# A change to a kernel

A Trainium2 kernel in raw Bass. Each change is traced through the code before it is run; then its result is given, and at the end why.

## The reference

~~~python
import numpy as np
import jax
import jax.numpy as jnp
def _softmax(x, axis=-1):
    return jax.nn.softmax(x, axis=axis)
def _gelu(x):
    return jax.nn.gelu(x, approximate=True)
def _silu(x):
    return jax.nn.silu(x)
def _sigmoid(x):
    return jax.nn.sigmoid(x)
def _layernorm(x, axis=-1, eps=1e-05):
    m = jnp.mean(x, axis=axis, keepdims=True)
    v = jnp.var(x, axis=axis, keepdims=True)
    return (x - m) / jnp.sqrt(v + eps)
def _scatter_add(tgt, idx, src, axis=0):
    return tgt.at[idx].add(src)
def _segment_sum(src, seg, n):
    return jax.ops.segment_sum(src, seg, n)
kernel_name = 'mk_gnn_ffn_d1_gnn_r16_15f1ed'
def setup_inputs(seed: int=0):
    np.random.seed(seed)
    _w = jnp.asarray
    def _rec_inputs():
        import jax
        import jax.numpy as jnp
        _gk = jax.random.key(seed)
        x = -0.0003713 + 1 * jax.random.normal(jax.random.fold_in(_gk, 1), (3125, 256), jnp.float32)
        src = jax.random.randint(jax.random.fold_in(_gk, 2), (50000,), 0, 3125, jnp.int32)
        dst = jnp.minimum((3125 * jax.random.uniform(jax.random.fold_in(_gk, 3), (50000,)) ** 2.0).astype(jnp.int32), 49999)
        _o = jnp.argsort(dst, stable=True)
        src = src[_o]
        dst = dst[_o]
        return (x, src, dst)
    x, src, dst = _rec_inputs()
    def _L0_gnn_setup():
        import jax, jax.numpy as jnp
        import numpy as np
        N = 3125
        E = 12500
        H = 8
        C = 256
        IN = 256
        NEG_SLOPE = 0.2
        EPS = 1e-16
        key = jax.random.key(seed)
        k1, k2, k3, k4, k5, k6 = jax.random.split(key, 6)
        glorot = lambda k, shape, fan: jax.random.normal(k, shape, jnp.float32) * np.sqrt(2.0 / fan)
        x = jax.random.normal(k1, (N, IN), jnp.float32)
        edge_index = jax.random.randint(k2, (2, E), 0, N, jnp.int32)
        W = glorot(k3, (IN, H * C), IN + H * C)
        att_src = glorot(k4, (H, C), C)
        att_dst = glorot(k5, (H, C), C)
        bias = jnp.zeros((C,), jnp.float32)
        return {'x': x, 'edge_index': edge_index, 'W': W, 'att_src': att_src, 'att_dst': att_dst, 'bias': bias}
    _L0_gnn_all = _L0_gnn_setup()
    _L0_gnn_in = {k: v for k, v in _L0_gnn_all.items() if k in ('W', 'att_src', 'att_dst', 'bias')}
    del _L0_gnn_all
    def _L0_ffn_setup():
        import jax, jax.numpy as jnp
        import numpy as np
        NUM_EXPERTS = 8
        TOP_K = 2
        B, S, D = (8, 512, 256)
        def _moe(tokens, router_w, w1, b1, w2, b2):
            N = tokens.shape[0]
            E = router_w.shape[0]
            logits = tokens.astype(jnp.float32) @ router_w.astype(jnp.float32).T
            probs = jax.nn.softmax(logits, axis=-1)
            rw, re = jax.lax.top_k(probs, TOP_K)
            if TOP_K > 1:
                rw = rw / jnp.maximum(rw.sum(-1, keepdims=True), 1e-12)
            rw = rw.astype(tokens.dtype)
            combine = jnp.zeros((N, E), tokens.dtype).at[jnp.arange(N)[:, None], re].set(rw)
            out = tokens
            for e in range(E):
                h = jax.nn.gelu(tokens @ w1[e] + b1[e], approximate=False)
                y = h @ w2[e] + b2[e]
                out = out + combine[:, e:e + 1] * y
            return out
        key = jax.random.key(seed)
        ks = jax.random.split(key, 4)
        scale = 1.0 / np.sqrt(D).astype(np.float32)
        return {'input_embeddings': jax.random.normal(ks[0], (B, S, D), jnp.float32), 'router_w': jax.random.normal(ks[1], (NUM_EXPERTS, D), jnp.float32) * scale, 'w1': jax.random.normal(ks[2], (NUM_EXPERTS, D, D), jnp.float32) * scale, 'b1': jnp.zeros((NUM_EXPERTS, D), jnp.float32), 'w2': jax.random.normal(ks[3], (NUM_EXPERTS, D, D), jnp.float32) * scale, 'b2': jnp.zeros((NUM_EXPERTS, D), jnp.float32)}
    _L0_ffn_all = _L0_ffn_setup()
    _L0_ffn_in = {k: v for k, v in _L0_ffn_all.items() if k in ('router_w', 'w1', 'b1', 'w2', 'b2')}
    del _L0_ffn_all
    return {'x': x, 'src': src, 'dst': dst, 'L0_gnn_W': _L0_gnn_in['W'], 'L0_gnn_att_src': _L0_gnn_in['att_src'], 'L0_gnn_att_dst': _L0_gnn_in['att_dst'], 'L0_gnn_bias': _L0_gnn_in['bias'], 'L0_ffn_router_w': _L0_ffn_in['router_w'], 'L0_ffn_w1': _L0_ffn_in['w1'], 'L0_ffn_b1': _L0_ffn_in['b1'], 'L0_ffn_w2': _L0_ffn_in['w2'], 'L0_ffn_b2': _L0_ffn_in['b2']}
def reference(x, src, dst, L0_gnn_W, L0_gnn_att_src, L0_gnn_att_dst, L0_gnn_bias, L0_ffn_router_w, L0_ffn_w1, L0_ffn_b1, L0_ffn_w2, L0_ffn_b2):
    import jax
    import jax.numpy as jnp
    def _L0_gnn_ref(x, edge_index, W, att_src, att_dst, bias):
        import jax, jax.numpy as jnp
        import numpy as np
        N = 3125
        E = 12500
        H = 8
        C = 256
        IN = 256
        NEG_SLOPE = 0.2
        EPS = 1e-16
        h = (x @ W).reshape(N, H, C)
        a_src = jnp.einsum('nhc,hc->nh', h, att_src)
        a_dst = jnp.einsum('nhc,hc->nh', h, att_dst)
        src, dst = (edge_index[0], edge_index[1])
        e = jax.nn.leaky_relu(a_src[src] + a_dst[dst], NEG_SLOPE)
        m = jax.ops.segment_max(e, dst, num_segments=N)
        e = jnp.exp(e - m[dst])
        denom = jax.ops.segment_sum(e, dst, num_segments=N)
        alpha = e / (denom[dst] + EPS)
        msg = h[src] * alpha[:, :, None]
        out = jax.ops.segment_sum(msg, dst, num_segments=N)
        return out.mean(axis=1) + bias
    def _L0_ffn_ref(input_embeddings, router_w, w1, b1, w2, b2):
        import jax, jax.numpy as jnp
        import numpy as np
        NUM_EXPERTS = 8
        TOP_K = 2
        B, S, D = (8, 512, 256)
        def _moe(tokens, router_w, w1, b1, w2, b2):
            N = tokens.shape[0]
            E = router_w.shape[0]
            logits = tokens.astype(jnp.float32) @ router_w.astype(jnp.float32).T
            probs = jax.nn.softmax(logits, axis=-1)
            rw, re = jax.lax.top_k(probs, TOP_K)
            if TOP_K > 1:
                rw = rw / jnp.maximum(rw.sum(-1, keepdims=True), 1e-12)
            rw = rw.astype(tokens.dtype)
            combine = jnp.zeros((N, E), tokens.dtype).at[jnp.arange(N)[:, None], re].set(rw)
            out = tokens
            for e in range(E):
                h = jax.nn.gelu(tokens @ w1[e] + b1[e], approximate=False)
                y = h @ w2[e] + b2[e]
                out = out + combine[:, e:e + 1] * y
            return out
        b, s, d = input_embeddings.shape
        tokens = input_embeddings.reshape(b * s, d)
        return _moe(tokens, router_w, w1, b1, w2, b2).reshape(b, s, d)
    edge_index = jnp.stack([src, dst])
    x = x + _L0_gnn_ref(_layernorm(x, axis=-1), edge_index, L0_gnn_W, L0_gnn_att_src, L0_gnn_att_dst, L0_gnn_bias)
    x = x + _L0_ffn_ref(_layernorm(x, axis=-1)[None], L0_ffn_router_w, L0_ffn_w1, L0_ffn_b1, L0_ffn_w2, L0_ffn_b2)[0]
    return x
_drawn_inputs = setup_inputs
def setup_inputs(seed=0):
    import zlib
    import numpy as np
    out = dict(_drawn_inputs(seed))
    spreads = {'L0_gnn_bias': (0.0, 0.1), 'L0_ffn_b1': (0.0, 0.327), 'L0_ffn_b2': (0.0, 0.1)}
    factors = {'L0_gnn_att_dst': 3.394}
    for name, (base, spread) in spreads.items():
        noise = np.random.default_rng([zlib.crc32(name.encode()), seed]).standard_normal(out[name].shape)
        drawn = base * np.exp(spread * noise) if base else spread * noise
        out[name] = jnp.asarray(drawn.astype(out[name].dtype))
    for name, factor in factors.items():
        out[name] = (out[name] * factor).astype(out[name].dtype)
    return out
~~~

## The kernel

This version passes the check below. Parts that the changes do not touch are left out, as marked.

~~~python
from contextlib import ExitStack
import concourse.bass as bass
from concourse import mybir
F32 = mybir.dt.float32
I32 = mybir.dt.int32
U8 = mybir.dt.uint8
ALU = mybir.AluOpType
ACT = mybir.ActivationFunctionType
AX_X = mybir.AxisListType.X
P = 128
BIG = 1e30
LN_EPS = 1e-5
SOFTMAX_EPS = 1e-16
NEG_SLOPE = 0.2
RSQRT_MAGIC = float(0x5F3759DF)
NEWTON_STEPS = 3
EXP_LOW = -87.0
LOG2E = 1.4426950408889634
ROUND = 12582912.0
EXP2_COEF = [1.53533621e-04, 1.33988746e-03, 9.61843736e-03, 5.55033247e-02, 2.40226479e-01, 6.93147203e-01]
CHUNKS = 16
BLK = 128
GROUP_KB = 3
GROUP_PLAN = ((3, 16),) * 6 + ((2, 16),) * 3 + ((1, 8),)
QUAD = 4
ITER = 16
HOME = 32
UNIT = 2
SPREAD = 20
OVER = SPREAD - UNIT
SLOTS = HOME + OVER
ACC_RING = 3
SPREAD_RING = 8
TURN_BLOCKS = 4
TURNED_BANKS = (2, 4, 5, 6)
FIRST_GATHERS = 32
UNROLL = 5
NORM_ENDS = (5, 10, 15, 20, 24, 25)
TN_RING = 10
RAW_RING = 3
AGG_RING = 3
EARLY = 2
XS_RING = 4
Y_RING = 4
OUT_RING = 8
def gat_moe_kernel(nc, x, src, dst, W, att_src, att_dst, gnn_bias, router_w, w1, b1, w2, b2, out):
    N, D = x.shape
    E = src.shape[0]
    H, C = att_src.shape
    NX = router_w.shape[0]
    TILES = -(-N // P)
    FULL = N // P
    LAST = N - FULL * P
    NB = -(-E // (BLK * 2 * QUAD)) * 2 * QUAD
    EP = NB * BLK
    TURN_ROWS = NB // TURN_BLOCKS
    RUN = TURN_BLOCKS * BLK
    TURN_LAST = E - (TURN_ROWS - 1) * RUN
    HOMES = P // HOME
    LAST_WHOLE = LAST // 16 * 16
    TURN_WHOLE = TURN_ROWS // 16 * 16
    NS = TILES * HOMES
    GB = CHUNKS * GROUP_KB
    ROOM = 2 * GB
    GROUPS = len(GROUP_PLAN)
    WHOLE = sum(kb == GROUP_KB for kb, _ in GROUP_PLAN)
    SHORT = GROUP_PLAN[WHOLE][0] * GROUP_PLAN[WHOLE][1]
    first_of = [sum(kb * ch for kb, ch in GROUP_PLAN[:g]) for g in range(GROUPS + 1)]
    LAST_BLOCKS = first_of[GROUPS] - first_of[GROUPS - 1]
    GL = GROUP_KB * BLK
    ITERS = -(-NB // ITER)
    PIECES = 2 * CHUNKS + 1
# ... lines 73 to 79 left out
    BANK = 512 // (UNIT * H)
    MAX_PLACE = (ACC_RING - 1) * BANK + HOME // UNIT - 1
    assert MAX_PLACE < 128 and UNIT == 2 and BANK == 32 and NS < 128
    ROW = D + H
    OVER_AT = HOME * H
    DUMMY_AT = SLOTS * H
    HOME_COLS = 2 * SLOTS * H
    node_table = nc.dram_tensor("node_table", [TILES * P, ROW], F32).ap()
    score_table = nc.dram_tensor("score_table", [TILES * P, H], F32).ap()
    starts_table = nc.dram_tensor("starts_table", [EP + TILES * P, H], F32).ap()
    dst_table = nc.dram_tensor("dst_table", [EP], I32).ap()
    agg_table = nc.dram_tensor("agg_table", [NS, P, HOME_COLS], F32).ap()
    CAP = TILES * P + P
    JOBS = 2 * N // P + NX
    SLOT_ROWS = NX * CAP + P
    SLOT = D + 2
    slot_table = nc.dram_tensor("slot_table", [SLOT_ROWS + 2 * P, SLOT], F32).ap()
    pick_table = nc.dram_tensor("pick_table", [2 * CAP + JOBS * P, D], F32).ap()
    with ExitStack() as ctx:
        def sb(name, shape, dt=F32):
            return ctx.enter_context(nc.sbuf_tensor(name, shape, dt))
        def sem(name):
            return ctx.enter_context(nc.semaphore(name))
        RING = ROOM * ROW
# ... lines 104 to 121 left out
        AGG = 2 * H * P
        RAW = HOMES * HOME_COLS
# ... lines 124 to 140 left out
        ybuf = [ring[:, o + j * D:o + (j + 1) * D] for j in range(Y_RING)]
        o += Y_RING * D
        w1_now = [ring[:, o + j * 2 * D:o + (j + 1) * 2 * D].rearrange("p (k n) -> p k n", k=2) for j in range(2)]
# ... lines 144 to 147 left out
        SCAN = GL + 5
        NSCAN = 11
        STAGE = HOME_COLS
# ... lines 151 to 177 left out
        ARENA = o
# ... lines 179 to 181 left out
        w1_sb = expert_w[:, 0, :].rearrange("p (e k n) -> p e k n", e=NX, k=2)
# ... lines 183 to 187 left out
        b2_bc = arena[:, o:o + NX * D].rearrange("p (e n) -> p e n", e=NX)
# ... lines 189 to 197 left out
        hot_room = sb("hot", [BLK, GB * SPREAD])
# ... lines 199 to 275 left out
        first_code = sb("first_code", [P, TILES])
        rev_ids = sb("rev_ids", [P, NX])
        slot_base = sb("slot_base", [P, NX])
        slots = sb("slots", [P, 2, TILES], I32)
        tokens = sb("tokens", [P, TILES])
        row_ids = sb("row_ids", [P, 2])
        in_last = sb("in_last", [P, 1])
        beyond = sb("beyond", [P, 2])
        before_me = sb("before_me", [P, P])
        ones_sq = sb("ones_sq", [P, P])
        counts = sb("counts", [P, NX])
        counts_i = sb("counts_i", [P, NX], I32)
        list_ends = sb("list_ends", [P, NX])
        job_ids = sb("job_ids", [P, JOBS])
        job_rev = sb("job_rev", [P, JOBS])
        job_tmp = sb("job_tmp", [P, 3, JOBS])
        job_expert = sb("job_expert", [1, JOBS], I32)
        job_row = sb("job_row", [1, JOBS], I32)
        fill_row = sb("fill_row", [1, NX], I32)
        job_keep = sb("job_keep", [P, JOBS], I32)
        job_trash = sb("job_trash", [P, JOBS], I32)
        dest_wide = sb("dest_wide", [P, NX])
        dest_big = sb("dest_big", [P, JOBS])
        dest_f = sb("dest_f", [P, 2])
        dest_i = sb("dest_i", [P, 2], I32)
        dest = [sb(f"dest{j}", [P, 1], I32) for j in range(Y_RING)]
        banks = ctx.enter_context(nc.psum_tensor("banks", [P, 8, 512], F32))
        bank = [banks[:, j, :] for j in range(8)]
        xsT_bank = [bank[0], bank[1]]
        h_bank = [bank[2], bank[3]]
        y_bank = [bank[4], bank[5]]
        columns = banks[:, :, :].rearrange("p (k b) n -> p k (b n)", k=2)
        turn_bank, piece_bank = bank[3], bank[7]
# ... lines 309 to 360 left out
        w1_ready, xs_turned, xsT_ready, up_done, h_ready, down_done, y_ready = (
            sem("w1_ready"), sem("xs_turned"), sem("xsT_ready"), sem("up_done"), sem("h_ready"), sem("down_done"),
            sem("y_ready"))
        y_sent = [sem(f"y_sent{j}") for j in range(Y_RING)]
        picked_in = [sem(f"picked_in{j}") for j in range(OUT_RING)]
        out_ready, out_stored = sem("out_ready"), sem("out_stored")
        def proj_bank(t):
            return (3, 7)[t] if t < 2 else (t - 2) % 4
        block_rows = dst_table.rearrange("(b j) -> b j", j=BLK)
        def kb_of(g):
            return GROUP_PLAN[g][0]
        def chunks_of(g):
            return GROUP_PLAN[g][1]
        def blocks_of(g):
            return chunks_of(g) * kb_of(g)
        def got_of(g):
            return g % 2 if g < GROUPS - 2 else g - GROUPS + 4
        def got_by(g):
            return 16 * sum(blocks_of(i) for i in range(g + 1) if got_of(i) == got_of(g))
        block = ctx.enter_context(nc.Block())
        @block.sync
        def _(sp):
# ... lines 383 to 460 left out
            def load_nodes(i):
                t0, t1 = i * UNROLL, min(FULL, (i + 1) * UNROLL)
                sp.dma_start(x_all[:, t0:t1, :], x[t0 * P:t1 * P, :].rearrange("(t p) d -> p t d", p=P))\
                    .then_inc(in_nodes[i], 16)
# ... lines 465 to 470 left out
            for t in range(2, TILES):
# ... lines 472 to 479 left out
                elif t - 6 < NX:
                    e = t - 6
                    sp.dma_start(w1_sb[:, e, :, :], w1[e].rearrange("(k p) n -> p k n", p=P)).then_inc(in_weights, 16)
                    sp.dma_start(w2_sb[:, e, :, :], w2[e].rearrange("(k p) n -> p k n", p=P)).then_inc(in_weights, 16)
                elif t - 6 == NX:
# ... lines 485 to 490 left out
            for j in range(JOBS):
                at = sp.value_load(job_row[0:1, j:j + 1], min_val=0, max_val=SLOT_ROWS - P)
                if j >= XS_RING:
                    sp.wait_ge(xs_turned, j - XS_RING + 1)
                    sp.wait_ge(y_ready, j - XS_RING + 1)
                sp.dma_start(xs[j % XS_RING], slot_table[bass.ds(at, P), :]).then_inc(xs_in[j % XS_RING], 16)
            for j in range(Y_RING):
                sp.wait_ge(y_sent[j], 16 * ((JOBS - j + Y_RING - 1) // Y_RING))
            picks = pick_table[0:2 * CAP, :].rearrange("(n k) d -> n (k d)", k=2)
            def store_out(t):
                sp.wait_ge(out_ready, t + 1)
                n = min(P, N - t * P)
                sp.dma_start(out[t * P:t * P + n, :], x_all[0:n, t, :]).then_inc(out_stored, 16)
# ... lines 504 to 513 left out
        def _(pool):
            count = [0]
            def link(ins):
                count[0] += 1
                ins.then_inc(pool_chain, 1)
                pool.wait_ge(pool_chain, count[0])
# ... lines 520 to 562 left out
            def gather(g, first, last):
                for s in range(first, last):
                    if g >= 2 and s % QUAD == 0:
                        pool.wait_ge(block_done, first_of[g] - ROOM + s + QUAD + 1)
                    b = first_of[g] + s
                    pool.indirect_dma_start(rows[:, b % ROOM, :], None, node_table,
                                            bass.IndirectOffsetOnAxis(idx[:, b:b + 1], 0)).then_inc(got[got_of(g)], 16)
            def far_blocks(g):
                pool.wait_ge(alpha_ready, g + 1)
                for i in range(first_of[g] // ITER, -(-first_of[g + 1] // ITER)):
                    is_far = pool.value_load(far[0:1, i:i + 1], min_val=0, max_val=2 * NS)
                    with pool.If(is_far > 0):
                        before_i = pool.value_load(far_before[0:1, i:i + 1], min_val=0, max_val=NB)
                        with pool.Fori(0, min(ITER, NB - i * ITER) // 2) as s:
                            for j in range(2):
# ... lines 578 to 584 left out
                                before = pool.value_load(extra_before[0:1, bass.ds(b, 1)], min_val=0, max_val=NB + NS)
                                at = pool.value_load(home[0:1, bass.ds(b, 1)], min_val=0, max_val=NS - 1)
                                with pool.If(more > 0):
                                    with pool.Fori(0, more) as d:
# ... lines 589 to 591 left out
                                        to = pool.snap((at + d) % NS)
                                        pool.tensor_tensor(extra_rel[:, :], dst_far[:, bass.ds(b, 1)],
                                                           home_at[0:BLK, bass.ds(to, 1)], ALU.subtract)\
                                            .then_inc(extra_rel_ready, 1)
                                        pool.wait_ge(extra_rel_ready, n + 1)
                                        pool.tensor_tensor(extra_hot[:, 0, :], ids[0:BLK, :],
                                                           extra_rel[:, 0:1].to_broadcast([BLK, HOME]),
                                                           ALU.subtract).then_inc(extra_rel_ready2, 1)
                                        pool.wait_ge(extra_rel_ready2, n + 1)
                                        pool.sem_inc(pool_mark, 1)
                                        pool.tensor_single_scalar(extra_hot[:, 0, :], extra_hot[:, 0, :], 0.0,
                                                                  op=ALU.is_equal).then_inc(extra_hot_ready, 1)
                                        pool.wait_ge(extra_hot_ready, n + 1)
                                        pool.tensor_tensor(
                                            extra[:, bass.ds(n % 2, 1), :].rearrange("p o (d h) -> p o d h", h=H),
                                            extra_hot[:, :, :].unsqueeze(3).to_broadcast([BLK, 1, HOME, H]),
                                            alpha[:, bass.ds(b, 1), :].unsqueeze(2).to_broadcast([BLK, 1, HOME, H]),
                                            ALU.mult).then_inc(extra_ready, 1)
            pool.sem_inc(extra_ready, 1)
# ... lines 611 to 646 left out
                for t in range(t0, t0 + tiles):
                    pool.wait_ge(tn_ready, t + 1)
                    pool.tensor_copy(tn[t % TN_RING][:, D:D + 1], tokens[:, t:t + 1]).then_inc(pool_mark, 1)
                    pool.tensor_tensor(x_all[:, t, :], x_all[:, t, :], tn[t % TN_RING][:, 0:D], ALU.add).then_inc(base_ready, 1)
                pool.wait_ge(slots_ready, q + 1)
                for t in range(t0, t0 + tiles):
                    pool.tensor_copy(tn[t % TN_RING][:, D + 1:D + 2], first_code[:, t:t + 1]).then_inc(base_ready, 1)
                for t in range(t0, t0 + tiles):
                    pool.wait_ge(base_ready, 2 * t0 + tiles + (t - t0) + 1)
                    for k in range(2):
                        pool.indirect_dma_start(slot_table, bass.IndirectOffsetOnAxis(slots[:, k, t:t + 1], 0),
                                                tn[t % TN_RING], None).then_inc(sent[t % TN_RING], 16)
            for j in range(JOBS):
                pool.wait_ge(y_ready, j + 1)
                pool.indirect_dma_start(pick_table, bass.IndirectOffsetOnAxis(dest[j % Y_RING][:, :], 0),
                                        ybuf[j % Y_RING], None).then_inc(y_sent[j % Y_RING], 16)
        @block.tensor
        def _(pe):
            pe.sem_inc(block_done, 1)
            pe.sem_inc(extra_done, 2)
            pe.sem_inc(far_done, 2)
            pe.wait_ge(consts_ready, 1)
            pe.wait_ge(edges_ready, 1)
            for a in (1, 0):
                for r in range(TURN_BLOCKS):
                    m = pe.transpose(bank[a][:, r * TURN_ROWS:(r + 1) * TURN_ROWS], edges_f[:, a, r * BLK:(r + 1) * BLK],
                                     ident[0:TURN_ROWS, 0:TURN_ROWS])
            m.then_inc(edgesT_done, 1)
            pe.wait_ge(dst_ready, 1)
            pe.matmul(bank[7][:, 0:NB], ones_row[0:1, :], dst_far[0:1, :], start=True, stop=True).then_inc(first_bc_done, 1)
            pe.matmul(bank[3][0:1, 0:NB], ident[:, BLK - 1:BLK], dst_far[:, :], start=True, stop=True).then_inc(last_row_done, 1)
# ... lines 678 to 714 left out
            def add_block(at, lhs, weights):
                for k in range(2):
                    m = pe.matmul(columns[:, k, bass.ds(at * (UNIT * H), SPREAD * H)], lhs[:, k * P:(k + 1) * P], weights,
                                  start=False, stop=True, skip_group_check=True)
                return m
            def blocks(it, slot, parity, quads):
                is_far = pe.value_load(far[0:1, bass.ds(it, 1)], min_val=0, max_val=2 * NS)
                with pe.If(is_far < 1):
                    for q in quads:
                        word = pe.value_load(words[0:1, bass.ds(it * (ITER // QUAD) + q, 1)], min_val=0, max_val=2 ** 31 - 1)
                        at_homes = pe.value_load(home_words[0:1, bass.ds(it * (ITER // QUAD) + q, 1)], min_val=0, max_val=2 ** 31 - 1)
                        mid = pe.snap((at_homes // 256) % 128 + 1)
                        last = pe.snap((at_homes // 256 ** 3) % 128 + 1)
# ... lines 728 to 763 left out
            def turn_scores(g, kb):
                pe.wait_ge(e_ready, g + 1)
                for k in range(kb):
                    m = pe.transpose(turn_bank[:, k * BLK:(k + 1) * BLK], edge_e[:, k, :], ident[:, :])
                m.then_inc(eT_done, 1)
            def gather_pieces(g, chunks):
                pe.wait_ge(pieces_ready, g + 1)
                pe.matmul(piece_bank[0:H, 0:6 * CHUNKS], head_sel[0:H * chunks, :], piece_in[0:H * chunks, :, :],
                          start=True, stop=True).then_inc(pieces_done, 1)
            def return_pieces(g):
                pe.wait_ge(fac_ready, g + 1)
                pe.matmul(piece_bank[:, 128:128 + PIECES], head_selT[:, :], piece_f[:, :], start=True, stop=True)
                pe.matmul(piece_bank[:, 192:192 + H], ones8[:, :], fac_diag[:, :], start=True, stop=True).then_inc(fac_done, 1)
            def turn_alpha(g, kb):
                pe.wait_ge(alpha_scan, g + 1)
                for k in range(kb):
                    m = pe.transpose(turn_bank[:, k * P:(k + 1) * P], buf_X[:, k * BLK:(k + 1) * BLK], ident[:, :])
                m.then_inc(alphaT_done, 1)
# ... lines 782 to 829 left out
            def turn_tn(t):
                pe.wait_ge(tn_ready, t + 1)
                if t >= 2:
                    pe.wait_ge(tT_ready, t - 1)
                for k in range(2):
                    m = pe.transpose(bank[4 + t % 2][:, k * P:(k + 1) * P],
                                     tn[t % TN_RING][:, k * P:(k + 1) * P], ident[:, :])
                m.then_inc(tr_done, 1)
            def router(s, t):
                pe.wait_ge(tT_ready, t + 1)
                if s == 0 and t > 0:
                    pe.wait_ge(logits_read, t // UNROLL)
                for k in range(2):
                    m = pe.matmul(bank[6][:, s * NX:(s + 1) * NX], tT[t % 2][:, k, :], router_sb[:, k, :],
                                  start=(k == 0), stop=(k == 1))
                m.then_inc(logit_done, 1)
            def positions(q):
                pe.wait_ge(taken_ready, q + 1)
                pe.matmul(bank[7][:, 0:UNROLL * NX], before_me[:, :], pick_tmp[:, :, :], start=True, stop=False)
                pe.matmul(bank[7][:, 0:UNROLL * NX], ones_sq[:, :], taken[:, q * UNROLL:(q + 1) * UNROLL, :],
                          start=False, stop=True).then_inc(pos_done, 1)
            def turn_and_route(t):
                turn_tn(t)
                if t % UNROLL:
                    router((t - 1) % UNROLL, t - 1)
                if t % UNROLL == UNROLL - 1:
                    router(t % UNROLL, t)
# ... lines 857 to 871 left out
            def turn_xs(j):
                pe.wait_ge(xs_in[j % XS_RING], 16 * (j // XS_RING + 1))
                if j >= 2:
                    pe.wait_ge(xsT_ready, j - 1)
                for k in range(2):
                    m = pe.transpose(xsT_bank[j % 2][:, k * P:(k + 1) * P], xs[j % XS_RING][:, k * P:(k + 1) * P], ident[:, :])
                m.then_inc(xs_turned, 1)
            def up(j):
                pe.wait_ge(w1_ready, j + 1)
                pe.wait_ge(xsT_ready, j + 1)
                if j >= 2:
                    pe.wait_ge(h_ready, j - 1)
                for f in range(2):
                    for k in range(2):
                        m = pe.matmul(h_bank[j % 2][:, f * P:(f + 1) * P],
                                      w1_now[j % 2][:, k, f * P:(f + 1) * P],
                                      xsT[j % 2][:, k, :], start=(k == 0), stop=(k == 1))
                m.then_inc(up_done, 1)
            def down(j):
                e = pe.value_load(job_expert[0:1, j:j + 1], min_val=0, max_val=NX - 1)
                pe.wait_ge(h_ready, j + 1)
                if j >= 2:
                    pe.wait_ge(y_ready, j - 1)
                for f in range(2):
                    m = pe.matmul(y_bank[j % 2][:, 0:D], h_sb[j % 2][:, f, :],
                                  w2_sb[:, bass.ds(e, 1), f, :].rearrange("p e n -> p (e n)"),
                                  start=(f == 0), stop=(f == 1))
                m.then_inc(down_done, 1)
# ... lines 900 to 912 left out
        def _(act):
# ... lines 914 to 920 left out
            def count_blocks(n):
                if n >= 2:
                    act.wait_ge(blocks_counted, n - 1)
                act.activation(count_junk[n % 2], bank[7][:, 0:NB], ACT.Sign, bias=node_half[:, n:n + 1], scale=-1.0,
                               accum_out=counted[:, n:n + 1]).then_inc(blocks_counted, 1)
# ... lines 926 to 945 left out
            for r in range(ACC_RING):
                act.copy(bank[r], zeros[:, 0:1].to_broadcast([P, 512]))
                act.copy(bank[r + 4], zeros[:, 0:1].to_broadcast([P, 512])).then_inc(acc_free, 1)
            def marks(v):
                return [act.value_load(row[0:1, v:v + 1], min_val=low, max_val=high)
                        for row, low, high in ((blocks_to, 1, NB + 1), (extras_to, 2, NB + NS + 2), (need, 1, GROUPS))]
            now = marks(0)
            for v in range(NS):
# ... lines 954 to 967 left out
                act.wait_ge(drained, 2 * v + 2)
                act.copy(views[1], zeros[:, 0:1].to_broadcast([P, SLOTS * H])).then_inc(acc_free, 1)
                act.dma_start(agg_table[v], stage[j]).then_inc(stage_out[j], 16)
            act.wait_ge(in_small, 16 * 5)
            def own_part(t):
                act.wait_ge(raw_in[t % RAW_RING], 16 * (t // RAW_RING + 1))
                if t >= AGG_RING:
                    act.wait_ge(proj_done, t - AGG_RING + 1)
                elif t == 2:
                    for j in range(ACC_RING):
                        act.wait_ge(stage_out[j], 16 * ((NS - j + ACC_RING - 1) // ACC_RING))
                to = aggt[t % AGG_RING].rearrange("p (k h) (v n) -> p k h v n", k=2, n=HOME)
                for k in range(2):
                    a = act.copy(to[:, k, :, :, OVER:HOME],
                                 raw[t % RAW_RING][:, :, k, OVER:HOME, :].rearrange("p v n h -> p h v n"))
                a.then_inc(agg_own, 1)
            def copy_tT(t):
                act.wait_ge(tr_done, t + 1)
                act.copy(tT[t % 2][:, :, :], bank[4 + t % 2][:, 0:D].rearrange("p (k n) -> p k n", k=2)).then_inc(tT_ready, 1)
            def exps(q):
                act.wait_ge(shift_ready, q + 1)
                act.activation(logits[:, :, :], logits[:, :, :], ACT.Exp).then_inc(exp_ready, 1)
# ... lines 990 to 1005 left out
            for e in range(NX):
                at = act.value_load(fill_row[0:1, e:e + 1], min_val=0, max_val=NX * CAP - P)
                act.dma_start(slot_table[bass.ds(at, P), :], zero_rows[:, :]).then_inc(filled, 16)
            act.dma_start(slot_table[NX * CAP:NX * CAP + P, :], zero_rows[:, :]).then_inc(filled, 16)
            act.wait_ge(jobs_ready, 1)
            def copy_xsT(j):
                act.wait_ge(xs_turned, j + 1)
                if j >= 2:
                    act.wait_ge(up_done, j - 1)
                act.copy(xsT[j % 2][:, :, :], xsT_bank[j % 2][:, 0:D].rearrange("p (k n) -> p k n", k=2)).then_inc(xsT_ready, 1)
            def gelus(j):
                e = act.value_load(job_expert[0:1, j:j + 1], min_val=0, max_val=NX - 1)
                act.wait_ge(up_done, j + 1)
                if j >= 2:
                    act.wait_ge(down_done, j - 1)
                for f in range(2):
                    g = act.activation(h_sb[j % 2][:, f, :], h_bank[j % 2][:, f * P:(f + 1) * P], ACT.Gelu,
                                       bias=b1_sb[:, bass.ds(e, 1), f:f + 1].rearrange("p e n -> p (e n)"))
                g.then_inc(h_ready, 1)
# ... lines 1025 to 1031 left out
        def _(dve):
            count = [0]
            def link(ins):
                count[0] += 1
                ins.then_inc(dve_chain, 1)
                dve.wait_ge(dve_chain, count[0])
            def inv_sqrt(chained, y, var, t, half_v):
                chained(dve.tensor_scalar(half_v, var, LN_EPS, None, ALU.add))
                chained(dve.tensor_single_scalar(t.bitcast(I32), half_v.bitcast(I32), 1, op=ALU.arith_shift_right))
                chained(dve.tensor_scalar(y.bitcast(I32), t.bitcast(I32), -1.0, RSQRT_MAGIC, ALU.mult, ALU.add))
                chained(dve.tensor_scalar(half_v, half_v, -0.5, None, ALU.mult))
                for _ in range(NEWTON_STEPS):
                    chained(dve.tensor_tensor(t, y, y, ALU.mult))
                    chained(dve.tensor_tensor(t, t, half_v, ALU.mult))
                    chained(dve.scalar_tensor_tensor(y, t, 1.5, y, ALU.add, ALU.mult))
            def exp(to, x, u, n, r, q):
                link(dve.tensor_scalar(r, x, LOG2E, EXP_LOW * LOG2E, ALU.mult, ALU.max))
                link(dve.tensor_scalar(u, r, ROUND, None, ALU.add))
                link(dve.tensor_scalar(n, u, ROUND, None, ALU.subtract))
                link(dve.tensor_tensor(r, r, n, ALU.subtract))
                link(dve.tensor_scalar(u.bitcast(I32), n, 127.0, 2.0 ** 23, ALU.add, ALU.mult))
                link(dve.tensor_scalar(q, r, EXP2_COEF[0], None, ALU.mult))
                for c in EXP2_COEF[1:]:
                    link(dve.scalar_tensor_tensor(q, q, c, r, ALU.add, ALU.mult))
                link(dve.scalar_tensor_tensor(to, q, 1.0, u, ALU.add, ALU.mult))
# ... lines 1057 to 1232 left out
            def flags(g):
# ... lines 1234 to 1236 left out
                dve.wait_ge(in_scan[g % 2], 16 * (2 if g == 0 else g // 2 + 1 + (g % 2 == 0) + (g == GROUPS - 1)))
                dve.tensor_tensor(keep[:, 0:n + 1], line[:, 0:n + 1], line[:, 1:n + 2], ALU.is_equal).then_inc(scan_read, 1)
                dve.wait_ge(scan_read, g + 1)
                link(dve.tensor_scalar(reset[:, 0:n + 1], keep[:, 0:n + 1], 1.0, BIG, ALU.subtract, ALU.mult))
# ... lines 1241 to 1252 left out
            def scores(g):
                kb, nb = kb_of(g), blocks_of(g)
                slot = first_of[g] % ROOM
                dve.wait_ge(got[got_of(g)], got_by(g))
                link(dve.tensor_tensor(edge_z[:, 0:nb, :], rows[:, slot:slot + nb, D:ROW], score_d[:, first_of[g]:first_of[g + 1], :],
                                       ALU.add))
                z = edge_z[:, 0:nb, :].rearrange("p (c k) h -> p k c h", k=kb)
                for k in range(kb):
                    link(dve.scalar_tensor_tensor(edge_e[:, k, 0:H * chunks_of(g)].rearrange("p (c h) -> p c h", h=H), z[:, k, :, :], NEG_SLOPE,
                                                  z[:, k, :, :], ALU.mult, ALU.max))
                dve.sem_inc(e_ready, 1)
            def local_softmax(g):
                n = kb_of(g) * BLK
                F, M, X, U, V, R, Q = (b[:, 0:n] for b in (buf_F, buf_M, buf_X, buf_U, buf_N, buf_R, buf_Q))
# ... lines 1267 to 1278 left out
                dve.tensor_tensor(piece_in[:, :, :], chunk_sel[:, :].unsqueeze(1).to_broadcast([P, 6, CHUNKS]),
                                  ends[:, :].unsqueeze(2).to_broadcast([P, 6, CHUNKS]), ALU.mult).then_inc(pieces_ready, 1)
                link(dve.tensor_scalar(M, M, SOFTMAX_EPS, None, ALU.add))
                link(dve.reciprocal(M, M))
                link(dve.tensor_tensor(X, X, M, ALU.mult))
            def join_pieces(g):
# ... lines 1285 to 1289 left out
                F, X, U, V, R, Q = (b[:, :] for b in (piece_f, piece_x, piece_u, piece_n, piece_r, piece_q))
                M, S = piece_m[:, :], piece_s[:, :]
# ... lines 1292 to 1305 left out
            def weigh(g):
                n = kb_of(g) * BLK
                X, T = buf_X[:, 0:n], buf_R[:, 0:n]
# ... lines 1309 to 1319 left out
            def bound(g):
                at = dve.value_load(bound_home[0:1, g - 1:g], min_val=0, max_val=NS - 1)
                return at, [dve.value_load(row[0:1, g - 1:g], min_val=0, max_val=ACC_RING * 512 - H)
                            for row in (bound_main, bound_over)]
            def rescale(g, at, cols):
                if g > 0:
                    dve.wait_ge(block_done, first_of[g] + 1)
                    if g == GROUPS - 1:
                        dve.wait_ge(whole_done, 1)
                    dve.wait_ge(acc_free, at + 1)
                    for col in cols:
                        for k in range(2):
                            sums = columns[:, k, bass.ds(col, H)]
                            link(dve.tensor_tensor(sums, sums, old_scale[:, :], ALU.mult))
                dve.sem_inc(rescaled, 1)
            def take_alpha(g):
                kb, nb = kb_of(g), blocks_of(g)
                dve.wait_ge(alphaT_done, g + 1)
                to = alpha[:, first_of[g]:first_of[g + 1], :].rearrange("p (c k) h -> p k c h", k=kb)
                for k in range(kb):
                    a = dve.tensor_copy(to[:, k, :, :],
                                        turn_bank[:, k * P:k * P + H * chunks_of(g)].rearrange("p (c h) -> p c h", h=H))
                    if k < kb - 1:
                        link(a)
                a.then_inc(alpha_ready, 1)
                dve.wait_ge(alpha_ready, g + 1)
            def spreads(g):
                for q in range(blocks_of(g) // QUAD):
                    quad = first_of[g] // QUAD + q
                    if quad >= SPREAD_RING:
                        dve.wait_ge(block_done, (quad - SPREAD_RING + 1) * QUAD + 1)
                    s = quad % SPREAD_RING * QUAD
                    dve.tensor_tensor(
                        spread[:, s:s + QUAD, :].rearrange("p s (d h) -> p s d h", h=H),
                        hot[:, q * QUAD:(q + 1) * QUAD, :].unsqueeze(3).to_broadcast([BLK, QUAD, SPREAD, H]),
                        alpha[:, quad * QUAD:(quad + 1) * QUAD, :].unsqueeze(2).to_broadcast([BLK, QUAD, SPREAD, H]),
                        ALU.mult).then_inc(spread_ready, 1)
# ... lines 1357 to 1397 left out
            def bc(v, tiles):
                return v.unsqueeze(2).to_broadcast([P, tiles, NX])
            def add_node(t):
                dve.wait_ge(bias_added, t + 1)
                dve.wait_ge(proj_done, t + 1)
                dve.scalar_tensor_tensor(x_all[:, t, :], bank[proj_bank(t)][:, 0:D], 1.0 / H, x_all[:, t, :], ALU.mult, ALU.add)\
                    .then_inc(y1_ready, 1)
                dve.wait_ge(y1_ready, t + 1)
                link(dve.bn_stats(stats[:, t, :], x_all[:, t, :]))
# ... lines 1407 to 1423 left out
            def route(q):
# ... lines 1425 to 1427 left out
                r = [row5[:, n, 0:tiles] for n in range(8)]
                rev = rev_ids[:, :].unsqueeze(1).to_broadcast([P, tiles, NX])
                dve.wait_ge(logit_done, t0 + tiles)
                scores = bank[6][:, 0:tiles * NX].rearrange("p (s e) -> p s e", e=NX)
                link(dve.tensor_reduce(r[0], scores, AX_X, ALU.max))
                dve.tensor_tensor(L, scores, bc(r[0], tiles), ALU.subtract).then_inc(shift_ready, 1)
                dve.wait_ge(shift_ready, q + 1)
                dve.sem_inc(logits_read, 1)
                dve.wait_ge(exp_ready, q + 1)
                link(dve.tensor_reduce(r[1], L, AX_X, ALU.add))
                link(dve.reciprocal(r[1], r[1]))
                link(dve.tensor_tensor(Pr, L, bc(r[1], tiles), ALU.mult))
                link(dve.tensor_reduce(r[2], Pr, AX_X, ALU.max))
                link(dve.tensor_tensor(A, Pr, bc(r[2], tiles), ALU.is_equal))
                link(dve.tensor_tensor(A, A, rev, ALU.mult))
                link(dve.tensor_reduce(first_code[:, t0:t0 + tiles], A, AX_X, ALU.max))
                link(dve.tensor_tensor(one, rev, bc(first_code[:, t0:t0 + tiles], tiles), ALU.is_equal))
                link(dve.scalar_tensor_tensor(Pr, one, -2.0, Pr, ALU.mult, ALU.add))
                link(dve.tensor_reduce(r[3], Pr, AX_X, ALU.max))
                link(dve.tensor_tensor(A, Pr, bc(r[3], tiles), ALU.is_equal))
                link(dve.tensor_tensor(A, A, rev, ALU.mult))
                link(dve.tensor_reduce(r[4], A, AX_X, ALU.max))
                link(dve.tensor_tensor(two, rev, bc(r[4], tiles), ALU.is_equal))
                if t0 + tiles == TILES:
                    link(dve.tensor_scalar(one[:, tiles - 1, :], one[:, tiles - 1, :], in_last[:, 0:1], None, ALU.mult))
# ... lines 1453 to 1457 left out
                link(dve.tensor_tensor(r[5], r[2], r[3], ALU.add))
                link(dve.tensor_scalar(r[5], r[5], 1e-12, None, ALU.max))
                link(dve.reciprocal(r[5], r[5]))
                link(dve.tensor_tensor(weight[0][:, t0:t0 + tiles], r[2], r[5], ALU.mult))
                link(dve.tensor_tensor(weight[1][:, t0:t0 + tiles], r[3], r[5], ALU.mult))
                dve.wait_ge(pos_done, q + 1)
                link(dve.tensor_tensor(Pr, bank[7][:, 0:tiles * NX].rearrange("p (s e) -> p s e", e=NX),
                                       slot_base[:, :].unsqueeze(1).to_broadcast([P, tiles, NX]), ALU.add))
                for k, which in ((0, one), (1, two)):
                    link(dve.tensor_tensor(A, Pr, which, ALU.mult))
                    link(dve.tensor_reduce(r[6 + k], A, AX_X, ALU.add))
                    if t0 + tiles == TILES:
                        link(dve.tensor_tensor(r[6 + k][:, tiles - 1:tiles], r[6 + k][:, tiles - 1:tiles], beyond[:, k:k + 1], ALU.add))
# ... lines 1471 to 1484 left out
                    add_node(t)
                normalise(done, end - done)
                done = end
            route(TILES // UNROLL - 1)
            dve.wait_ge(counts_done, 1)
            jt = [job_tmp[:, n, :] for n in range(3)]
            link(dve.tensor_copy(counts[:, :], bank[6][:, 128:128 + NX]))
            link(dve.tensor_tensor(list_ends[:, :], counts[:, :], slot_base[:, :], ALU.add))
            link(dve.tensor_copy(fill_row[:, :], list_ends[0:1, :]))
            dve.sem_inc(fills_ready, 1)
            link(dve.tensor_scalar(list_ends[:, :], counts[:, :], float(P - 1), None, ALU.add))
            link(dve.tensor_copy(counts_i[:, :], list_ends[:, :]))
            link(dve.tensor_single_scalar(counts_i[:, :], counts_i[:, :], 7, op=ALU.arith_shift_right))
            link(dve.tensor_copy(dest_wide[:, :], counts_i[:, :]))
            link(dve.tensor_tensor_scan(list_ends[:, :], dest_wide[:, :], dest_wide[:, :], 0.0, ALU.add, ALU.bypass))
            link(dve.memset(job_tmp[:, 0:2, :], 0.0))
            for e in range(NX):
                link(dve.scalar_tensor_tensor(jt[0], job_ids[:, :], list_ends[:, e:e + 1], jt[0], ALU.is_ge, ALU.add))
                link(dve.tensor_scalar(jt[2], job_ids[:, :], list_ends[:, e:e + 1], list_ends[:, e:e + 1], ALU.is_ge, ALU.mult))
                link(dve.tensor_tensor(jt[1], jt[1], jt[2], ALU.max))
            link(dve.tensor_tensor(jt[1], job_ids[:, :], jt[1], ALU.subtract))
            link(dve.tensor_scalar(jt[1], jt[1], float(P), None, ALU.mult))
            link(dve.scalar_tensor_tensor(jt[2], jt[0], float(CAP), jt[1], ALU.mult, ALU.add))
            link(dve.tensor_scalar(jt[2], jt[2], float(NX * CAP), None, ALU.min))
            link(dve.tensor_copy(job_row[:, :], jt[2][0:1, :]))
            link(dve.tensor_scalar(jt[2], jt[0], float(NX - 1), None, ALU.min))
            link(dve.tensor_copy(job_expert[:, :], jt[2][0:1, :]))
            link(dve.tensor_scalar(job_rev[:, :], jt[0], -1.0, float(NX), ALU.mult, ALU.add))
            dve.sem_inc(jobs_ready, 1)
            dve.wait_ge(jobs_ready, 1)
            def bring_w1(j):
                e = dve.value_load(job_expert[0:1, j:j + 1], min_val=0, max_val=NX - 1)
                if j >= 2:
                    dve.wait_ge(up_done, j - 1)
                dve.tensor_scalar(w1_now[j % 2][:, :, :], w1_sb[:, bass.ds(e, 1), :, :].rearrange("p e k n -> p (e k) n"),
                                  ones_sq[:, 0:1], None, ALU.mult).then_inc(w1_ready, 1)
            dve.wait_ge(in_weights, 16 * 2 * NX)
            bring_w1(0)
            bring_w1(1)
            link(dve.tensor_scalar(jt[1], jt[1], node_ids[:, 0:1], None, ALU.add))
            link(dve.memset(jt[2], 0.0))
            for e in range(NX):
                link(dve.tensor_scalar(jt[0], job_rev[:, :], float(NX - e), counts[:, e:e + 1], ALU.is_equal, ALU.mult))
                link(dve.tensor_tensor(jt[2], jt[2], jt[0], ALU.add))
            link(dve.tensor_tensor(jt[2], jt[2], jt[1], ALU.is_gt))
            link(dve.tensor_scalar(jt[2], jt[2], -1.0, None, ALU.mult))
            link(dve.tensor_copy(job_keep[:, :], jt[2]))
            link(dve.tensor_scalar(jt[2], jt[2], float(2 * CAP + JOBS * P), None, ALU.mult))
            link(dve.tensor_copy(dest_big[:, :], job_trash[:, :]))
            link(dve.tensor_tensor(dest_big[:, :], dest_big[:, :], jt[2], ALU.add))
            link(dve.tensor_scalar(dest_big[:, :], dest_big[:, :], 0.0, None, ALU.max))
            link(dve.tensor_copy(job_trash[:, :], dest_big[:, :]))
            dve.wait_ge(in_b2, 16)
            for j in range(JOBS):
                e = dve.value_load(job_expert[0:1, j:j + 1], min_val=0, max_val=NX - 1)
                x = xs[j % XS_RING]
                dve.wait_ge(xs_in[j % XS_RING], 16 * (j // XS_RING + 1))
                link(dve.tensor_scalar(dest_f[:, 0:1], x[:, D + 1:D + 2], job_rev[:, j:j + 1], 1.0, ALU.not_equal, ALU.mult))
                link(dve.tensor_tensor(dest_i[:, 0:1], dest_f[:, 0:1], x[:, D:D + 1], ALU.add))
                if j >= Y_RING:
                    dve.wait_ge(y_sent[j % Y_RING], 16 * (j // Y_RING))
                link(dve.tensor_tensor(dest_i[:, 1:2], dest_i[:, 0:1], job_keep[:, j:j + 1], ALU.bitwise_and))
                link(dve.tensor_tensor(dest[j % Y_RING][:, :], dest_i[:, 1:2], job_trash[:, j:j + 1], ALU.bitwise_or))
                if j + 2 < JOBS:
                    bring_w1(j + 2)
                dve.wait_ge(down_done, j + 1)
                dve.tensor_tensor(ybuf[j % Y_RING], y_bank[j % 2][:, 0:D], b2_bc[:, bass.ds(e, 1), :].rearrange("p e n -> p (e n)"),
                                  ALU.add).then_inc(y_ready, 1)
            for t in range(TILES):
                dve.wait_ge(picked_in[t % OUT_RING], 16 * (t // OUT_RING + 1))
                dve.wait_ge(base_ready, 2 * TILES)
                link(dve.scalar_tensor_tensor(x_all[:, t, :], picked[t % OUT_RING][:, 0, :], weight[0][:, t:t + 1],
                                              x_all[:, t, :], ALU.mult, ALU.add))
                dve.scalar_tensor_tensor(x_all[:, t, :], picked[t % OUT_RING][:, 1, :], weight[1][:, t:t + 1],
                                         x_all[:, t, :], ALU.mult, ALU.add).then_inc(out_ready, 1)
_INS = ['x', 'src', 'dst', 'L0_gnn_W', 'L0_gnn_att_src', 'L0_gnn_att_dst', 'L0_gnn_bias', 'L0_ffn_router_w',
        'L0_ffn_w1', 'L0_ffn_b1', 'L0_ffn_w2', 'L0_ffn_b2']
def kernel(**inputs):
    import numpy as _np
    import concourse.bacc as _bacc
    from concourse import mybir as _mybir
    from concourse.bass_utils import run_bass_kernel_spmd as _run
    nc = _bacc.Bacc("TRN2", target_bir_lowering=False, num_devices=1)
    arrays, args = {}, []
    for name in _INS:
        a = _np.ascontiguousarray(inputs[name])
        arrays[f"in_{name}"] = a
        args.append(nc.dram_tensor(f"in_{name}", a.shape, _mybir.dt.from_np(a.dtype), kind="ExternalInput").ap())
    args.append(nc.dram_tensor("out_0", inputs['x'].shape, _mybir.dt.float32, kind="ExternalOutput").ap())
# ... lines 1574 to 1577 left out
~~~

## The check

Each version is built for the chip and then run in the instruction-level simulator with its race detector on. The run must end, and the outputs must be finite and agree with the reference within bounds. A version can fail by a data race, a semaphore race, a deadlock, NaN or inf, wrong values, a read of memory that it has not written, or a refusal by the build. The simulator fills memory that was never written with NaN and refuses most reads of bytes that still belong to an earlier tile. The race detector takes semaphore waits and drains, with what follows from them, as order. Queue order serves between TensorE's matmuls and transposes, except in the row-tile case below; on another engine it does not order a compute instruction's write after an earlier compute instruction's read, whatever the distance. It also counts as data races, when nothing orders them, two engines on one PSUM bank and 32-partition quadrant, reads included; two matmuls from different row tiles of one tiling mode into one bank and quadrant; and two Pool instructions in which different Q7 cores both read or both write the same 16 partitions, the cores being counted from each operand's start partition. A wait on an engine's compute instruction covers its earlier compute instructions. Most reads of SBUF or PSUM bytes last written under another tensor's name are refused, padding included.

## Change 1, to the kernel above

~~~diff
--- before.py
+++ after.py
@@ -659,7 +659,7 @@
             for j in range(JOBS):
                 pool.wait_ge(y_ready, j + 1)
                 pool.indirect_dma_start(pick_table, bass.IndirectOffsetOnAxis(dest[j % Y_RING][:, :], 0),
-                                        ybuf[j % Y_RING], None).then_inc(y_sent[j % Y_RING], 16)
+                                        ybuf[j % Y_RING], None, compute_op=ALU.add).then_inc(y_sent[j % Y_RING], 16)
         @block.tensor
         def _(pe):
             pe.sem_inc(block_done, 1)
~~~

### Trace

1. The diff has one hunk, in the Pool loop `for j in range(JOBS)`. The scatter of `ybuf[j % Y_RING]` into `pick_table` at the rows in `dest[j % Y_RING]` gains `compute_op=ALU.add`. Semaphore `y_sent`, its increment of 16, the ring index, the shapes and the offsets stay the same. The destination rows are now read as well as written.

2. Is the operation legal for its engine? The issuer is Pool, so this is SWDGE. The Trainium skill's DMA page ties per-element accumulate to SWDGE and allows an indirect scatter with accumulate-add. The source is `ybuf`, a `[P, D]` F32 slice of `ring`. The destination is `nc.dram_tensor("pick_table", [2 * CAP + JOBS * P, D], F32)`. Both sides are F32 with rows of 256 elements, 1024 bytes. No PSUM is involved and no cast is asked for. Nothing printed gives the build a reason to refuse.

3. Do rows repeat inside one DMA? With N = 3125, TILES = 25, CAP = 25*128 + 128 = 3328 and JOBS = 6250 // 128 + 8 = 48 + 8 = 56. The view `pick_table[0:2 * CAP, :].rearrange("(n k) d -> n (k d)", k=2)` gives each token n two rows, 2n and 2n + 1. For a kept slot, the row is the carried token code plus the `not_equal` flag, masked by `job_keep`. The row's size leaves 56*128 = 7168 trash rows from 6656 on, one range per job. One token's first and second experts differ, so rows 2n and 2n + 1 each have one writer. The plain version needed the same uniqueness for its values.

4. Do two jobs' accumulates touch the same bytes? Job 0 uses `dest[0]` and increments `y_sent[0]`; job 1 uses `dest[1]` and `y_sent[1]`. Pool waits only for `y_ready` between them, so DMAs 0 to 3 may be in flight together. Job 4's write of `dest[0]` follows `dve.wait_ge(y_sent[j % Y_RING], 16 * (j // Y_RING))`, here 16. Their destination rows are disjoint by step 3, so the new reads meet no other job's write. The missing order among jobs therefore loses no addition.

5. Timing at the ends: job 0 waits `y_ready >= 1`, a middle job 27 waits 28, and job 55 waits 56. DVE increments `y_ready` once per job, after the add into `ybuf`. For j = 55, SP has waited all four `y_sent` totals: 14 jobs per slot, 16*14 = 224. Only then does SP reach the code after `picks = ...`. The counts are unchanged, so no wait can hang and the reads of `picks` follow every scatter.

6. What value does the accumulate read? An accumulate reads the destination row, adds the source and writes it back. Which instruction wrote the row before? The printed uses of `pick_table` are its allocation, this scatter, and SP's `picks` view, used for reading. The printed fills are for another table: `act.dma_start(slot_table[bass.ds(at, P), :], zero_rows[:, :])` for eight experts, and one more at `NX * CAP`. Those are `slot_table` rows of width D + 2, not `pick_table`. No printed line zeros `pick_table`. The left-out ranges in SP, Pool and Activation cannot be inspected, but the plain scatter overwrote every row later used and so had no need of a fill.

7. The value followed through job 0: partition 0 holds a finite y and the destination row is untouched. `pick_table` is an internal DRAM tensor, neither input nor output, so its memory starts as the simulator's NaN. NaN + y is NaN, written to the row. The same holds for job 27, and for job 55, whose rows may all be trash.

8. Does the NaN reach an output? SP waits for the scatters and the `picked` buffers come from `picks`. DVE then runs `scalar_tensor_tensor(x_all[:, t, :], picked[t % OUT_RING][:, 0, :], weight[0][:, t:t + 1], x_all[:, t, :], ALU.mult, ALU.add)`. NaN times a finite weight plus x is NaN. The second expert's row repeats it. `store_out(t)` sends this to `out` for t = 0, 12 and 24 alike. Nothing on the way selects or clamps the value.

9. Could the failure be named an unwritten read instead? The accumulate does read unwritten DRAM. Yet the check describes such memory as NaN-filled, while its refusal concerns bytes belonging to an earlier tile or another tensor's name. `pick_table` has its own allocation, so the NaN itself is the likelier report.

10. Weighing: legality, ordering, row uniqueness and semaphore counts all hold. The accumulate onto never-initialised `pick_table` is certain on every schedule and poisons every token row. The forecast is NaN, with a reported unwritten read as second choice. A pass would need zeroed DRAM or an unseen fill.

Verdict before the run: it produces NaN or inf (chance of passing: 7 in 100).

### Result

The version produced NaN or inf.

~~~text
NonfiniteError: pick_table has 65536 nan elements, 100%
~~~

## Trying a fix

Steps 6 to 8 found this fault. NonfiniteError names `pick_table`; its 65536 elements fit one SP load of `picks`, likely 128 rows of 2 * 256, and 100% fits every such row starting as NaN before `compute_op=ALU.add`. A repair must zero the table before the first accumulate.

~~~diff
--- before.py
+++ after.py
@@ -365,4 +365,5 @@
         picked_in = [sem(f"picked_in{j}") for j in range(OUT_RING)]
         out_ready, out_stored = sem("out_ready"), sem("out_stored")
+        pick_zeroed = sem("pick_zeroed")
         def proj_bank(t):
             return (3, 7)[t] if t < 2 else (t - 2) % 4
@@ -657,4 +658,5 @@
                         pool.indirect_dma_start(slot_table, bass.IndirectOffsetOnAxis(slots[:, k, t:t + 1], 0),
                                                 tn[t % TN_RING], None).then_inc(sent[t % TN_RING], 16)
+            pool.wait_ge(pick_zeroed, 16 * ((2 * CAP + JOBS * P) // P))
             for j in range(JOBS):
                 pool.wait_ge(y_ready, j + 1)
@@ -1007,4 +1009,7 @@
                 at = act.value_load(fill_row[0:1, e:e + 1], min_val=0, max_val=NX * CAP - P)
                 act.dma_start(slot_table[bass.ds(at, P), :], zero_rows[:, :]).then_inc(filled, 16)
+            for r in range(0, 2 * CAP + JOBS * P, P):
+                act.dma_start(pick_table[r:r + P, :], zero_rows[:, 0:D]).then_inc(pick_zeroed, 16)
+            act.wait_ge(pick_zeroed, 16 * ((2 * CAP + JOBS * P) // P))
             act.dma_start(slot_table[NX * CAP:NX * CAP + P, :], zero_rows[:, :]).then_inc(filled, 16)
             act.wait_ge(jobs_ready, 1)
~~~

The 108 fills cover all 13824 rows, and Pool waits for 1728 before its first accumulate, so each used row becomes 0 + y. The final `filled` increment follows these reads of `zero_rows`, which protects any later reuse behind that full count. Risks are the unseen allocation and contents of `zero_rows`, one more semaphore, and a race report between accumulates in flight on disjoint rows. These are smaller than the evidence for a pass. Chance of passing: 83 in 100.

The patched version passed the check.

The run confirms the cure: with every row zeroed first, the accumulate stays and the check passes; it was not run on a chip. The forecast's "protects any later reuse" rests on left-out waits for `filled`, and the contents of `zero_rows` were a guess that the pass bears out. Activation's wait for all 108 fills before its last `slot_table` fill orders more than the accumulates need, and no run tested it alone.

## Why change 1 failed

The Trainium skill's DMA page says an accumulating DMA reads its destination and writes it later, so each row needs an initial value that is ordered before the first add. Before the change the scatter only overwrote its rows, so their old contents never counted.

A chip would be harmed too (not run): the add would take in whatever those HBM rows held, giving wrong results unless they were zero.

The trace in hindsight. The forecast was right. Step 6 decided it by listing the printed uses of `pick_table` and finding the only printed fills on `slot_table`; step 7 carried NaN + y into the row. The recounts hold: CAP 3328, JOBS 56, 7168 trash rows from 6656, 14 jobs per slot and 224.

Step 3's "one range per job" and its rows 2n and 2n + 1 rest on the unprinted set-up of `job_trash` and `tokens`. Step 7's "may all be trash" is a guess. Step 6 left an unseen fill open; the message settles that none reached the rows reported, and the patched version passes once the fills are there. Step 9's doubt is settled as well: the report is of NaN. It came on the way, earlier than the path to `out` in step 8.

To carry over. When a scatter that overwrites becomes an accumulating one, find the write that initialises each destination row before the first add; row uniqueness and correct semaphore counts do not supply it.
